# A change to a kernel

A Trainium2 kernel in raw Bass. Each change is traced through the code before it is run; then its result is given, and at the end why.

## The inputs

From the reference program:

~~~python
kernel_name = 'mk_flamingo_gated_d1_seqx_r4_973ce6'
~~~

The reference program's inputs, by name, type and shape:

~~~text
x: float32 [32, 256, 256]
ctx_1024: float32 [32, 256, 256]
g_xattn: float32 [1]
g_ffn: float32 [1]
L0_xattn_Wq: float32 [256, 256]
L0_xattn_bq: float32 [256]
L0_xattn_Wk: float32 [256, 256]
L0_xattn_bk: float32 [256]
L0_xattn_Wv: float32 [256, 256]
L0_xattn_bv: float32 [256]
L0_xattn_Wo: float32 [256, 256]
L0_xattn_bo: float32 [256]
L0_ffn_kernel: bfloat16 [256, 256]
L0_ffn_input_scale: float32 [1]
L0_ffn_kernel_scale: float32 [1]
L0_ffn_bias: bfloat16 [256]
~~~

## The kernel

This version passes the check below. Parts that the changes do not touch are left out, as marked.

~~~python
from contextlib import ExitStack
import concourse.bass as bass
from concourse import mybir
ALU = mybir.AluOpType
ACT = mybir.ActivationFunctionType
AX = mybir.AxisListType
BF16 = mybir.dt.bfloat16
F32 = mybir.dt.float32
I32 = mybir.dt.int32
P = 128
NB = 32
TOK = 256
E = 256
D = 16
NJ = E // D
EC = E // P
TT = TOK // P
TOPK = 64
GH = 8
GT = 2 * GH
RING = 4
OPS = 3
MASKS = 4
PARTS = 3
SPLITS = 96
EPS = 1e-5
BIG = 3.0e38
DROP = 2.0 ** 100
Q_LEVELS = (0, 0, 1, 1, 0, 2)
K_LEVELS = (0, 1, 0, 1, 2, 0)
ROUNDS = TOPK // 8
FINAL = 2 * GT + 9
GUIDES = 4
AIM = 60.5
WINDOW = 8
START = 0.25
SLOPE = 0.0040 / 2
NO_POINT = 1000.0
QUARTER = GT // GUIDES
MIX_LAG = 2
BANKS = 3
SIGNS = 3
JUNK = 4
def at(count):
    return max(count, 0) if isinstance(count, int) else count
def head_of(g, n):
    return 4 * (n % 4) + 2 * g + n // 4
def sign_buffer(phase, r, n):
    return (GH * (GUIDES * (phase + 1) + r) + n) % SIGNS
def earlier(b, p, u, g, n, lag, before):
    if n >= lag:
        return b, p, u, g, n - lag
    if before:
        return (b, p, u, 0, n + GH - lag) if g else (b - 1, 1 - p, (u - 1) % OPS, 1, n + GH - lag)
    return None
def build(nc, x, ctx_in, g_x, g_f, Wq, bq, Wk, bk, Wv, bv, Wo, bo, fk, s_in, s_k, fb, out):
    with ExitStack() as stack:
        def sb(name, shape, dt=F32):
            return stack.enter_context(nc.sbuf_tensor(name, shape, dt))
        def ps(name, shape, dt=F32):
            return stack.enter_context(nc.psum_tensor(name, shape, dt))
        def sem(name):
            return stack.enter_context(nc.semaphore(name))
# ... lines 64 to 74 left out
        v_aug = [sb(f"v_aug{p}", [P, 2 * NJ, 2 * D]) for p in range(2)]
        score_sb = sb("score_sb", [P, RING, GT, TOK])
        mx = sb("mx", [P, RING, GT])
        top = sb("top", [P, 2 * GT])
        topT = sb("topT", [P, 2 * GT])
        top_rest = sb("top_rest", [P, 2 * GT])
        parts = sb("parts", [P, PARTS, 2 * GT], BF16)
        thr = sb("thr", [P, RING, GT])
        max8 = sb("max8", [P, 8])
        X = [sb(f"X{k}", [P, 2, GT]) for k in range(RING)]
        A = [sb(f"A{k}", [P, 2, GT]) for k in range(2)]
        B = [sb(f"B{k}", [P, 2, GT]) for k in range(2)]
        AB = sb("AB", [P, 2, GT])
# ... lines 88 to 119 left out
        bv_row = sb("bv_row", [1, E])
        unfit = sb("unfit", [P, MASKS, 2, TOK], BF16)
        pT_sb = sb("pT_sb", [P, 2, 2 * TOK])
        o_sb = sb("o_sb", [P, NJ, 4 * D])
# ... lines 124 to 137 left out
        fbias_sb = masked[:, 2, :].bitcast(BF16).rearrange("p (t e) -> p t e", e=E)
        w_raw = score_sb[:, RING - 1, 0:EC, :]
        wT = [sb(f"wT{k}", [P, EC, E]) for k in range(4)]
        b_col = sb("b_col", [P, 3, EC])
# ... lines 142 to 218 left out
        s_step = sem("selection_steps")
        s_sel = sem("selected")
        s_P = sem("masks_ready")
        s_T = sem("exponents_in_psum")
        s_PT = sem("probs_ready")
        s_top = sem("maxima_gathered")
# ... lines 225 to 251 left out
        def carry(eng):
            eng.sem_inc(s_carrier, 1)
# ... lines 254 to 256 left out
        QK_MOVES = len(Q_LEVELS) * 16
        O_MOVES = (EC + 1) * 16
        V_MOVES = NJ * 16
        M_MOVES = 4 * PARTS * 16
        q_scr = nc.dram_tensor("q_scr", (3, E, TOK), BF16).ap()
        k_scr = nc.dram_tensor("k_scr", (3, E, TOK), BF16).ap()
        v_scr = nc.dram_tensor("v_scr", (TOK, E), F32).ap()
        o_scr = nc.dram_tensor("o_scr", (2 * D, NJ, TOK), F32).ap()
        r_scr = nc.dram_tensor("r_scr", (NJ, TOK), F32).ap()
        CONSTANTS = 34 + OPS
        def one_run(ap):
            return ap.rearrange("j (a k) -> (j a) k", k=NJ * TOK // P)
        def one(ap, b):
            return ap[bass.ds(b, 1)].rearrange("b p t e -> p (b t) e")
        def schedule(eng, batch):
            for b in range(4):
                batch(b, b % 2, b % OPS, lambda d, b=b: 0 <= b + d < NB)
            with eng.Fori(4, NB - 4, 2 * OPS) as start:
                i = nc.s_assert_within(start, 4, NB - 4 - 2 * OPS,
                                       skip_runtime_bounds_check_because="the loop's last start is one stride below its end")
                for k in range(2 * OPS):
                    batch(i + k, k % 2, (4 + k) % OPS, lambda d: True)
            for b in range(NB - 4, NB):
                batch(b, b % 2, b % OPS, lambda d, b=b: 0 <= b + d < NB)
        block = stack.enter_context(nc.Block())
        @block.sync
        def _(sp):
            def load_front(b):
                sp.wait_ge(s_xn[0], at(b))
                carry(sp)
                sp.dma_start(x_in[:], one(x_dram, b)).then_inc(s_x, 16)
                sp.wait_ge(s_ct, at(b))
                carry(sp)
                sp.dma_start(ctx_sb[:], one(ctx_dram, b)).then_inc(s_ctx, 16)
# ... lines 291 to 308 left out
            def store_values(b):
                sp.wait_ge(s_pv, b + 1)
                carry(sp)
                sp.wait_ge(s_va, at(V_MOVES * b))
                carry(sp)
                sp.dma_start(v_scr.rearrange("(t p) e -> p t e", p=P), proj[2][:]).then_inc(s_vd, 16)
            def move_values(b, p):
                sp.wait_ge(s_PV, at(16 * (b - 1)))
                carry(sp)
                sp.wait_ge(s_vd, 16 * (b + 1))
                carry(sp)
                with nc.allow_non_contiguous_dma(reason="one key row of a head is 64 bytes"):
                    by_block = v_scr.rearrange("(h t) (j d) -> j t h d", t=D, d=D)
                    for j in range(NJ):
                        c, rows = j // 8, D * (j % 8)
                        sp.dma_start(v_aug[p][rows:rows + D].rearrange("t (h c) d -> t c h d", c=2)[:, c, :, 0:D],
                                     by_block[j]).then_inc(s_va, 16)
            def move_maxima(b, u):
                sp.wait_ge(s_pk, 5 * b + 5)
                carry(sp)
                sp.wait_ge(s_T, at(16 * (b - OPS + 1)))
                carry(sp)
                for k in range(PARTS):
                    row = qs[u][SPLITS + k:SPLITS + k + 1].rearrange("o h (a c j) t -> o c (h a) (j t)", a=2, c=4)
                    for c in range(4):
                        sp.dma_start(row[:, c], parts[32 * c:32 * c + 32, k, :]).then_inc(s_mr, 16)
# ... lines 335 to 364 left out
            def store(b, p):
                sp.wait_ge(s_res, b + 1)
                carry(sp)
                sp.dma_start(one(out_dram, b), x_res[p][:]).then_inc(s_out, 16)
                sp.wait_ge(s_out, 16 * (b + 1))
                carry(sp)
# ... lines 371 to 408 left out
        def _(pool):
# ... lines 410 to 459 left out
            def front_layernorm(b):
                pool.wait_ge(s_ft, at(b))
                layernorm(b, 0, x_in, xn_sb)
# ... lines 463 to 484 left out
            def operands_by_head(b, u, k):
                pool.wait_ge((s_qm, s_km)[k], QK_MOVES * (b + 1))
                carry(pool)
                pool.wait_ge(s_T, at(16 * (b - OPS + 1)))
                carry(pool)
                nc.gpsimd.tensor_copy((qs, ks)[k][u][0:SPLITS].rearrange("d h j t -> d j h t"),
                                      rows[:].rearrange("d j (h t) -> d j h t", t=D)).then_inc((s_qh, s_kh)[k], 1)
            def gather_maxima(b, p):
                pool.wait_ge(s_copied, 16 * b + 16)
                carry(pool)
                nc.gpsimd.tensor_copy(top[:].rearrange("p (a g j) -> p g a j", a=4, j=2),
                                      mx[:, 2 * p:2 * p + 2, :].rearrange("p s (c a j) -> p (s c) a j", c=2, j=2)).then_inc(s_top, 1)
# ... lines 497 to 511 left out
            def normalise_attention(b, p):
                pool.wait_ge(s_xr, 16 * (b + 1))
                for t in range(TT):
                    ins = nc.gpsimd.tensor_tensor(x_res[p][:, t, :], x_res[p][:, t, :], bo_row[:], ALU.add)
                ins.then_inc(s_xg, 1)
                pool.wait_ge(s_rb, 16 * EC * (b + 1))
                pool.wait_ge(s_Om, O_MOVES * (b + 1))
                nc.gpsimd.tensor_tensor(attT[:], attT[:], recT[:], ALU.mult).then_inc(s_norm, 1)
            def second_layernorm(b, p):
                pool.wait_ge(s_y, at(b))
                carry(pool)
                layernorm(b, 1, x_res[p], xb_sb)
            def round_tokens(b):
                pool.wait_ge(s_mg, b + 1)
                nc.gpsimd.tensor_tensor(ysum_sb, y_sb[:], magic_sb[:], ALU.add).then_inc(s_add, 1)
                pool.wait_ge(s_add, b + 1)
                pool.wait_ge(s_qt, at(b))
                nc.gpsimd.tensor_tensor(xq_sb[:], ysum_sb, magic_sb[:], ALU.subtract).then_inc(s_q, 1)
# ... lines 530 to 562 left out
        def _(pe):
# ... lines 564 to 573 left out
            def transpose_tokens(b):
                pe.wait_ge(s_xn[0], b + 1)
                pe.wait_ge(s_pv, at(b))
                for c in range(EC):
                    for t in range(TT):
                        ins = nc.tensor.transpose(ps_a[:, c * TOK + t * P:c * TOK + t * P + P],
                                                  xn_sb[:, t, c * P:c * P + P], ident[:])
                ins.then_inc(s_ft, 1)
            def transpose_context(b):
                pe.wait_ge(s_ctx, 16 * b + 16)
                pe.wait_ge(s_fe, 2 * b + 1)
                for c in range(EC):
                    for t in range(TT):
                        ins = nc.tensor.transpose(ps_a[:, c * TOK + t * P:c * TOK + t * P + P],
                                                  ctx_sb[:, t, c * P:c * P + P], ident[:])
                ins.then_inc(s_ct, 1)
            def project(b, k, quantised):
                if k == 0:
                    pe.wait_ge(s_fe, 2 * b + 2)
                else:
                    pe.wait_ge(s_pe, 2 * b + 1)
                    pe.wait_ge(s_qe, at(quantised))
                src = (xT, cT)[k]
                for oc in range(EC):
                    for ic in range(EC):
                        ins = nc.tensor.matmul(ps_a[:, oc * TOK:(oc + 1) * TOK], wT[k][:, ic, oc * P:oc * P + P],
                                               src[:, ic, :], start=(ic == 0), stop=(ic == EC - 1))
                ins.then_inc(s_fp, 1)
            def project_values(b, updated):
                pe.wait_ge(s_pe, 2 * b + 2)
                pe.wait_ge(s_x1, at(updated))
                for t in range(TT):
                    for ic in range(EC):
                        nc.tensor.matmul(ps_a[:, t * E:(t + 1) * E], cT[:, ic, t * P:(t + 1) * P], wT[2][:, ic, :],
                                         start=(ic == 0), stop=False)
                    ins = nc.tensor.matmul(ps_a[:, t * E:(t + 1) * E], ones_r[:], bv_row[:], start=False, stop=True)
                ins.then_inc(s_fv, 1)
            def scores(b, u, g, n, read=None):
                H = 16 * b + GH * g + n
# ... lines 613 to 617 left out
                if read is not None:
                    pe.wait_ge(s_load, 2 * read + 1)
                for jh in range(2):
                    ins = nc.tensor.matmul(ps_s[:, n % 2, jh * TOK:(jh + 1) * TOK],
                                           qs[u][0:SPLITS, h, 8 * jh:8 * jh + 8, :].rearrange("d j t -> d (j t)"),
                                           ks[u][0:SPLITS, h, :, :].rearrange("d j t -> d (j t)"), start=True, stop=True)
                ins.then_inc(s_S, 1)
            def transpose_thresholds(i, slot, r):
                pe.wait_ge(s_thr, GUIDES * i + r + 1)
                pe.wait_ge(s_crd, GUIDES * i + r)
                nc.tensor.transpose(ps_xt, X[slot][:, 0, :], ident[:]).then_inc(s_xt, 1)
            def scores_by_key(u, g, n, bank):
                h = head_of(g, n)
                for kc in range(2):
                    nc.tensor.matmul(ps_t[:, bank, kc * TOK:(kc + 1) * TOK],
                                     ks[u][0:SPLITS, h, 8 * kc:8 * kc + 8, :].rearrange("d j t -> d (j t)"),
                                     qs[u][0:SPLITS, h, :, :].rearrange("d j t -> d (j t)"), start=(kc == 0), stop=False,
                                     skip_group_check=True)
            def less_thresholds(i, r, n, bank):
                if n == 0:
                    pe.wait_ge(s_mx, GUIDES * i + r + 1)
                both_chunks = minus_x[:].rearrange("t (o q) -> t o q", o=1).to_broadcast([GT, 2, P])
                for jh in range(2):
                    ins = nc.tensor.matmul(ps_t[:, bank, :].rearrange("p (c j q) -> p c j q", c=2, j=2)[:, :, jh, :],
                                           identb[0:GT, 2 * n + jh:2 * n + jh + 1].to_broadcast([GT, P]), both_chunks,
                                           start=False, stop=(jh == 1), skip_group_check=True)
                ins.then_inc(s_R, 1)
            def tally(i, par, r, n, buf):
                pe.wait_ge(s_G, GUIDES * GH * i + GH * r + n + 1)
                for jh in range(2):
                    for kc in range(2):
                        ins = nc.tensor.matmul(ps_cnt[par][:, 2 * n + jh:2 * n + jh + 1],
                                               sign[:, buf, kc * TOK + jh * P:kc * TOK + jh * P + P], ones_b[:],
                                               start=(kc == 0), stop=(kc == 1))
                if n == GH - 1:
                    ins.then_inc(s_cnt, 1)
            def exponents(b, p, u, g, n, bank, drained):
                H = 16 * b + GH * g + n
                h = head_of(g, n)
                if g == 0 and n == 0:
                    pe.wait_ge(s_mr, M_MOVES * (b + 1))
                pe.wait_ge(s_P, H + 1)
                if drained:
                    pe.wait_ge(s_PT, at(H))
                for kc in range(2):
                    nc.tensor.matmul(ps_t[:, bank, kc * TOK:(kc + 1) * TOK],
                                     ks[u][:, h, 8 * kc:8 * kc + 8, :].rearrange("d j t -> d (j t)"),
                                     qs[u][:, h, :, :].rearrange("d j t -> d (j t)"), start=True, stop=False)
                    for jh in range(2):
                        ins = nc.tensor.matmul(ps_t[:, bank, kc * TOK + jh * P:kc * TOK + jh * P + P],
                                               unfit[:, n % MASKS, jh, kc * P:kc * P + P], dropb[:], start=False, stop=(jh == 1))
                ins.then_inc(s_T, 1)
            def exponent_taken(b, p, u, g, n):
                pe.wait_ge(s_PT, 16 * b + GH * g + n + 1)
# ... lines 672 to 703 left out
            def mix(b, p, u, g, n):
                H = 16 * b + GH * g + n
# ... lines 706 to 717 left out
            def out_project(b, fed, projected):
                pe.wait_ge(s_norm, b + 1)
                pe.wait_ge(s_f, at(fed))
                pe.wait_ge(s_pe, projected)
                for t in range(TT):
                    for c in range(EC):
                        ins = nc.tensor.matmul(ps_a[:, t * E:(t + 1) * E], attT[:, c, t * P:t * P + P], wT[3][:, c, :],
                                               start=(c == 0), stop=(c == EC - 1))
                ins.then_inc(s_op, 1)
            def ffn_transposes(b, projected, valued, updated):
                pe.wait_ge(s_q, b + 1)
                pe.wait_ge(s_pe, projected)
                pe.wait_ge(s_pv, valued)
                pe.wait_ge(s_x1, at(updated))
                for c in range(EC):
                    for t in range(TT):
                        ins = nc.tensor.transpose(ps_xb[:, c * TOK + t * P:c * TOK + t * P + P],
                                                  xq_sb[:, t, c * P:c * P + P], identb[:])
                ins.then_inc(s_qt, 1)
            def ffn_matmul(b, projected):
                pe.wait_ge(s_qe, b + 1)
                pe.wait_ge(s_kq, 1)
                pe.wait_ge(s_pe, projected)
                for t in range(TT):
                    for c in range(EC):
                        ins = nc.tensor.matmul(ps_a[:, t * E:(t + 1) * E], xqT[:, c, t * P:t * P + P], kq_sb[:, c, :],
                                               start=(c == 0), stop=(c == EC - 1))
                ins.then_inc(s_fm, 1)
            def sum_unsure(i, copied):
                pe.wait_ge(s_copied, copied)
                pe.wait_ge(s_flag, i + 1)
                nc.tensor.matmul(ps_uns, ones_c[:], unsure_b[:], start=True, stop=True).then_inc(s_fsum, 1)
# ... lines 750 to 764 left out
            def batch(b, p, u, has):
                for g in range(2):
                    phase = (2 * u + g) % BANKS
                    mb, mp, mu, mg = (b - 1, 1 - p, (u - 1) % OPS, 1) if g == 0 else (b, p, u, 0)
                    mixes = g == 1 or has(-1)
                    guided = g == 0 or has(1)
                    cb, cp, cu, cg = (b, p, u, 1) if g == 0 else (b + 1, 1 - p, (u + 1) % OPS, 0)
                    def lagged(n):
                        return earlier(mb, mp, mu, mg, n, MIX_LAG, has(-1)) if mixes else None
                    for r in range(GUIDES):
                        first, second = lagged(2 * r), lagged(2 * r + 1)
                        last = None
                        if mixes and (r or has(-1)):
                            last = earlier(mb, mp, mu, mg, 2 * r, MIX_LAG + 1, has(-1)) if r else None
                        if mixes and r == 0 and has(-1):
                            last = earlier(mb, mp, mu, mg, 0, MIX_LAG + 1, True)
                        middle = None
                        if r == 0 and mixes:
                            middle = lambda: sum_unsure(2 * mb + mg, 16 * (b + 1) + GH * g + 1 if has(1) else 16 * NB)
                        if guided:
                            count_round(cb, cp, cu, cg, r, phase, first, second, last, middle)
# ... lines 786 to 809 left out
                            mix(*first)
                        if second:
                            mix(*second)
                        for k in (2 * r + 2, 2 * r + 3):
                            if k < GH and has(1):
                                scores(b + 1, (u + 1) % OPS, g, k, 2 * b + g - 1 if k == 2 and mixes else None)
                            if k >= GH and g == 0 and has(1):
                                scores(b + 1, (u + 1) % OPS, 1, k - GH)
                            if k >= GH and g == 1 and has(2):
                                scores(b + 2, (u + 2) % OPS, 0, k - GH)
                        if r < GUIDES - 1 and guided:
                            transpose_thresholds(2 * cb + cg, 2 * cp + cg, r + 1)
                        if r == GUIDES - 1 and has(1):
                            transpose_thresholds(2 * (b + 1) + g, 2 * (1 - p) + g, 0)
            schedule(pe, batch)
            LAST = (NB - 1) % OPS
            for n in range(GH + MIX_LAG):
                if n == 0:
                    sum_unsure(2 * NB - 1, 16 * NB)
                if n >= MIX_LAG:
                    h = NB - 1, 1, LAST, 1, n - MIX_LAG
                else:
                    h = NB - 1, 1, LAST, 0, GH + n - MIX_LAG
                exponents(*h, n % BANKS, True)
                mix(*h)
                if n == 3:
                    ffn_transposes(NB - 3, 2 * NB, NB, NB - 2)
                if n == 5:
                    ffn_matmul(NB - 3, 2 * NB)
                if n == 7:
                    out_project(NB - 2, NB - 2, 2 * NB)
            for b in (NB - 2, NB - 1):
                if b == NB - 1:
                    out_project(b, NB - 1, 2 * NB)
                ffn_transposes(b, 2 * NB, NB, b + 1)
                ffn_matmul(b, 2 * NB)
        @block.scalar
        def _(act):
            for k in range(4):
                act.wait_ge(s_wps, k + 1)
                nc.scalar.copy(wT[k][:].rearrange("p c e -> p (c e)"), ps_a[:]).then_inc(s_wev, 1)
            act.wait_ge(s_small, 16 * 11)
            nc.scalar.activation(tg[:], gates[:], ACT.Tanh).then_inc(s_tanh, 1)
            def evacuate_tokens(b):
                act.wait_ge(s_ft, b + 1)
                act.wait_ge(s_fp, at(2 * b - 1))
                nc.scalar.copy(xT[:].rearrange("p c t -> p (c t)"), ps_a[:]).then_inc(s_fe, 1)
            def evacuate_context(b):
                act.wait_ge(s_ct, b + 1)
                act.wait_ge(s_fp, at(2 * b))
                act.wait_ge(s_fv, at(b))
                nc.scalar.copy(cT[:].rearrange("p c t -> p (c t)"), ps_a[:]).then_inc(s_fe, 1)
            def evacuate_projection(b, k):
                act.wait_ge(s_fp, 2 * b + k + 1)
                act.wait_ge(s_sp, at(10 * (b - 1) + 5 + 5 * k))
                for c in range(EC):
                    ins = nc.scalar.activation(proj[k][:, c, :], ps_a[:, c * TOK:(c + 1) * TOK], ACT.Identity,
                                               bias=b_col[:, k, c:c + 1], scale=(D ** -0.5 if k == 0 else 1.0))
                ins.then_inc(s_pe, 1)
            def evacuate_values(b):
                act.wait_ge(s_fv, b + 1)
                act.wait_ge(s_vd, at(16 * b))
                nc.scalar.copy(proj[2][:].rearrange("p t e -> p (t e)"), ps_a[:]).then_inc(s_pv, 1)
            def negate_thresholds(i, r):
                act.wait_ge(s_xt, GUIDES * i + r + 1)
                nc.scalar.activation(minus_x[:], ps_xt, ACT.Copy, scale=-1.0).then_inc(s_mx, 1)
            def signs(i, r, n, buf, bank):
                act.wait_ge(s_R, GUIDES * GH * i + GH * r + n + 1)
                nc.scalar.activation(sign[:, buf, :], ps_t[:, bank, :], ACT.Sign).then_inc(s_G, 1)
            def final_counts(i, slot, t):
                if t == 0:
                    act.wait_ge(s_fin, FINAL * i + 1)
                if t % JUNK == 0:
                    act.wait_ge(s_fc, 4 * i + t // 4)
                ins = nc.scalar.activation(act_junk[:, t % JUNK, :], score_sb[:, slot, t, :], ACT.Sign, scale=-1.0,
                                           bias=X[slot][:, 0, t:t + 1], accum_out=final_count[:, t:t + 1])
                if t % 4 == 3:
                    ins.then_inc(s_fc, 1)
            def masks_of(i, slot, n):
                H = GH * i + n
                act.wait_ge(s_sel, i + 1)
                act.wait_ge(s_T, at(H - MASKS + 1))
                for jh in range(2):
                    t = 2 * n + jh
                    ins = nc.scalar.activation(unfit[:, n % MASKS, jh, :], score_sb[:, slot, t, :], ACT.Relu, scale=-1.0,
                                               bias=thr[:, slot, t:t + 1])
                ins.then_inc(s_P, 1)
            def exps(b, p, u, g, n, bank):
                H = 16 * b + GH * g + n
                act.wait_ge(s_T, H + 1)
                act.wait_ge(s_PV, at(H - 1))
                nc.scalar.activation(pT_sb[:, n % 2, :], ps_t[:, bank, :], ACT.Exp).then_inc(s_PT, 1)
            def evacuate_mixed(b, g, half):
                if g == 0 and half == 0:
                    act.wait_ge(s_od, at(64 * b))
                act.wait_ge(s_PV, 16 * b + 8 * g + 4 * half + 4)
                q = 2 * g + half
                nc.scalar.copy(o_sb[:, :, D * q:D * q + D],
                               ps_o[:, half * TOK:(half + 1) * TOK].rearrange("p (j t) -> p j t", t=D)).then_inc(s_O, 1)
            def evacuate_quantised(b):
                act.wait_ge(s_qt, b + 1)
                act.wait_ge(s_fm, at(b))
                nc.scalar.copy(xqT[:].rearrange("p c t -> p (c t)"), ps_xb).then_inc(s_qe, 1)
            def evacuate_ffn(b):
                act.wait_ge(s_fm, b + 1)
                act.wait_ge(s_fb, at(b))
                nc.scalar.activation(f_sb[:].rearrange("p t e -> p (t e)"), ps_a[:], ACT.Copy, scale=oscl[:]).then_inc(s_f, 1)
            act.wait_ge(s_init, 3)
            act.wait_ge(s_id, CONSTANTS)
            for b in range(2):
                evacuate_tokens(b)
                evacuate_context(b)
                evacuate_projection(b, 0)
                evacuate_projection(b, 1)
                evacuate_values(b)
            def round_of_signs(i, r, phase, i_final, final_slot, first, second, mixed):
                bank = [(phase + r + k) % BANKS for k in range(GH + 2)]
                if i is not None:
                    negate_thresholds(i, r)
                for n in range(GH):
                    if i is not None:
                        signs(i, r, n, sign_buffer(phase, r, n), bank[n if n < 4 else n + 1])
                    if n == 3 and first:
                        exps(*first, bank[4])
                    if n == 3 and mixed:
                        evacuate_mixed(*mixed)
                    if n == 7 and second:
                        exps(*second, bank[9])
                    if n % 2 and i_final is not None:
                        final_counts(i_final, final_slot, 4 * r + n // 2)
            def batch(b, p, u, has):
                for g in range(2):
                    phase = (2 * u + g) % BANKS
                    mb, mp, mu, mg = (b - 1, 1 - p, (u - 1) % OPS, 1) if g == 0 else (b, p, u, 0)
                    mixes = g == 1 or has(-1)
                    guided = g == 0 or has(1)
                    def lagged(n):
                        return earlier(mb, mp, mu, mg, n, MIX_LAG, has(-1)) if mixes else None
                    for r in range(GUIDES):
                        mixed = None
                        if r == 3 and mixes:
                            mixed = mb, mg, 0
                        if r == 1 and mixes and has(-1):
                            mixed = (b - 1, g, 1)
                        round_of_signs(2 * b + g + 1 if guided else None, r, phase, 2 * b + g, 2 * p + g,
                                       lagged(2 * r), lagged(2 * r + 1), mixed)
                        if mixes:
                            masks_of(2 * mb + mg, 2 * mp + mg, 2 * r)
                            masks_of(2 * mb + mg, 2 * mp + mg, 2 * r + 1)
                        if has(2) and (g, r) == (0, 0):
                            evacuate_tokens(b + 2)
                        if has(2) and (g, r) == (0, 1):
                            evacuate_context(b + 2)
                        if has(2) and (g, r) == (0, 2):
                            evacuate_projection(b + 2, 0)
                        if has(-3) and (g, r) == (0, 3):
                            evacuate_quantised(b - 3)
                        if has(-3) and (g, r) == (1, 1):
                            evacuate_ffn(b - 3)
                        if has(2) and (g, r) == (1, 0):
                            evacuate_projection(b + 2, 1)
                        if has(2) and (g, r) == (1, 3):
                            evacuate_values(b + 2)
            for r in range(GUIDES):
                round_of_signs(0, r, BANKS - 1, None, None, None, None, None)
            schedule(act, batch)
            LAST = (NB - 1) % OPS
            for n in range(GH + MIX_LAG):
                if n >= MIX_LAG:
                    h = NB - 1, 1, LAST, 1, n - MIX_LAG
                else:
                    h = NB - 1, 1, LAST, 0, GH + n - MIX_LAG
                if n < GH:
                    masks_of(2 * NB - 1, RING - 1, n)
                exps(*h, n % BANKS)
                if n == 1:
                    evacuate_mixed(NB - 1, 0, 1)
                if n == 5:
                    evacuate_mixed(NB - 1, 1, 0)
                if n == 5:
                    evacuate_quantised(NB - 3)
                if n == 7:
                    evacuate_ffn(NB - 3)
            evacuate_mixed(NB - 1, 1, 1)
            for b in (NB - 2, NB - 1):
                evacuate_quantised(b)
                evacuate_ffn(b)
        @block.vector
        def _(dve):
            def moments(b, k, src):
                dve.wait_ge(s_xn[k], at(b))
                for t in range(TT):
                    nc.vector.bn_stats(stat6[k][:, t, :], src[:, t, :]).then_inc(s_bn[k], 1)
                dve.wait_ge(s_bn[k], at(TT * b + TT))
                carry(dve)
                for t in range(TT):
                    ins = nc.vector.bn_aggr(mv[k][:, t, :], stat6[k][:, t, :])
                ins.then_inc(s_mv[k], 1)
            def front_moments(b):
                dve.wait_ge(s_x, 16 * (b + 1))
                moments(b, 0, x_in)
            front_moments(0)
            dve.wait_ge(s_small, 16 * 11)
            nc.vector.tensor_scalar(b_col[:, 0, :], b_col[:, 0, :], D ** -0.5, None, ALU.mult).then_inc(s_init, 1)
            nc.vector.tensor_tensor(oscl[:], scl[:, 0:1], scl[:, 1:2], ALU.mult).then_inc(s_init, 1)
            dve.wait_ge(s_tanh, 1)
            nc.vector.tensor_scalar(bo_row[:], bo_row[:], tg[:, 0:1], None, ALU.mult).then_inc(s_init, 1)
            nc.vector.reciprocal(rscl[:], scl[:]).then_inc(s_init, 1)
            dve.wait_ge(s_init, 4)
            def exponent(dst, src):
                return nc.vector.tensor_scalar(dst.bitcast(I32), src.bitcast(I32), 0x7F800000, None, ALU.bitwise_and)
            def magnitude(dst, src):
                return nc.vector.tensor_scalar(dst.bitcast(I32), src.bitcast(I32), 0x7FFFFFFF, None, ALU.bitwise_and)
            def magic(dst):
                return nc.vector.tensor_scalar(dst, dst, 2.0 ** -6, 1.5 * 2.0 ** 20, ALU.max, ALU.mult)
            def link(ins, value):
                ins.then_inc(s_init, 1)
                dve.wait_ge(s_init, at(value))
            link(nc.vector.tensor_scalar(y_sb[:], fk_sb[:], rscl[:, 1:2], None, ALU.mult), 5)
            link(exponent(magic_sb[:], y_sb[:]), 6)
            link(magic(magic_sb[:]), 7)
            link(nc.vector.tensor_tensor(set_sb, y_sb[:], magic_sb[:], ALU.add), 8)
            link(nc.vector.tensor_tensor(y_sb[:], set_sb, magic_sb[:], ALU.subtract), 9)
            link(magnitude(yabs_sb, y_sb[:]), 10)
            link(nc.vector.tensor_scalar(set_sb, yabs_sb, 448.0, 3.0e38, ALU.is_gt, ALU.mult), 11)
            link(nc.vector.tensor_scalar(set_sb, set_sb, 3.0e38, None, ALU.mult), 12)
            link(nc.vector.tensor_tensor(magic_sb[:], set_sb, set_sb, ALU.subtract), 13)
            nc.vector.tensor_tensor(kq_sb[:], y_sb[:], magic_sb[:], ALU.add).then_inc(s_kq, 1)
            dve.wait_ge(s_kq, 1)
            def copy_scores(i, slot, n, jh):
                H = GH * i + n
                if jh == 0:
                    dve.wait_ge(s_S, H + 1)
                    dve.wait_ge(s_P, at(H - RING * GH + 1))
                t = 2 * n + jh
                ins = nc.vector.tensor_scalar(score_sb[:, slot, t, :], ps_s[:, n % 2, jh * TOK:(jh + 1) * TOK], 0.0, None, ALU.add, ALU.max, accum_out=mx[:, slot, t:t + 1])
                if jh == 1:
                    ins.then_inc(s_copied, 1)
            def start_thresholds(i, slot):
                x = X[slot]
                dve.wait_ge(s_copied, GH * i + GH)
                carry(dve)
                dve.wait_ge(s_thr, at(GUIDES * i))
                carry(dve)
                nc.vector.tensor_scalar(x[:, 0, :], mx[:, slot, :], START, None, ALU.mult).then_inc(s_thr, 1)
                nc.vector.memset(A[slot % 2][:], NO_POINT)
                nc.vector.memset(B[slot % 2][:], -NO_POINT).then_inc(s_t0, 1)
                dve.wait_ge(s_t0, i + 1)
                carry(dve)
            def update_thresholds(i, slot, r):
                x = X[slot]
                lo_side, hi_side = A[slot % 2], B[slot % 2]
# ... lines 1062 to 1095 left out
                yield
                dve.wait_ge(s_upd, 4)
                nc.vector.tensor_tensor(chord[:], chord[:], product[:], ALU.mult).then_inc(s_upd, 1)
                yield
                dve.wait_ge(s_upd, 5)
                nc.vector.tensor_tensor(chord[:], lo_side[:, 0, :], chord[:], ALU.subtract).then_inc(s_upd, 1)
                yield
                dve.wait_ge(s_upd, 6)
                ins = nc.vector.copy_predicated(x[:, 0, :], both[:], chord[:])
                if r < GUIDES - 1:
                    ins.then_inc(s_thr, 1)
                    dve.sem_clear(s_upd)
                else:
                    ins.then_inc(s_upd, 1)
                    yield
                    dve.wait_ge(s_upd, 7)
                    dve.sem_clear(s_upd)
            def final_tiles(i, slot, q):
                tiles = range(q * QUARTER, (q + 1) * QUARTER)
                base = FINAL * i + 2 * QUARTER * q + (q > 0)
                dve.wait_ge(s_fin, base)
                carry(dve)
                if q == 0:
                    nc.vector.tensor_copy(following[:, :, 0], X[slot][:, 0, :]).then_inc(s_fin, 1)
                    base += 1
                for k, t in enumerate(tiles):
                    nc.vector.scalar_tensor_tensor(masked[:, k, :], score_sb[:, slot, t, :], X[slot][:, 0, t:t + 1],
                                                   score_sb[:, slot, t, :], ALU.is_le, ALU.mult).then_inc(s_fin, 1)
                yield
                dve.wait_ge(s_fin, base + QUARTER)
                carry(dve)
                for k, t in enumerate(tiles):
                    nc.vector.max(following[:, t, 1:], masked[:, k, :]).then_inc(s_fin, 1)
            def final_thresholds(i, slot):
                base = FINAL * i + 2 * GT + 1
                dve.wait_ge(s_fc, 4 * i + 4)
                carry(dve)
                dve.wait_ge(s_fin, base)
                carry(dve)
                nc.vector.tensor_tensor(s65[:], following[:, :, 1], X[slot][:, 0, :], ALU.is_ge).then_inc(s_fin, 1)
                yield
                dve.wait_ge(s_fin, base + 1)
                nc.vector.scalar_tensor_tensor(s64[:], s65[:], 4.0 * TOK, final_count[:],
                                               ALU.mult, ALU.add).then_inc(s_fin, 1)
                counts = s64[:].rearrange("p (t o) -> p t o", o=1).to_broadcast([P, GT, WINDOW])
                places = ranks[:].rearrange("p (o r) -> p o r", o=1).to_broadcast([P, GT, WINDOW])
                yield
                dve.wait_ge(s_fin, base + 2)
                nc.vector.tensor_tensor(place[:], counts, places, ALU.is_equal).then_inc(s_fin, 1)
                yield
                dve.wait_ge(s_fin, base + 3)
                nc.vector.tensor_tensor(pick[:], place[:], following[:, :, 0:WINDOW], ALU.mult).then_inc(s_fin, 1)
                nc.vector.tensor_tensor(pick65[:], place[:], following[:, :, 1:1 + WINDOW], ALU.mult).then_inc(s_fin, 1)
                yield
                dve.wait_ge(s_fin, base + 5)
                nc.vector.tensor_reduce(s64[:], pick[:], AX.X, ALU.add).then_inc(s_fin, 1)
                nc.vector.tensor_reduce(s65[:], pick65[:], AX.X, ALU.add).then_inc(s_fin, 1)
                yield
                dve.wait_ge(s_fin, base + 7)
                nc.vector.tensor_copy(thr[:, slot, :], s64[:]).then_inc(s_fin, 1)
                nc.vector.scalar_tensor_tensor(unsure_b[:], s65[:], 0.0, s64[:], ALU.max, ALU.is_ge).then_inc(s_flag, 1)
            def select_tile(slot, t):
                s = score_sb[:, slot, bass.ds(t, 1), :].rearrange("p o k -> p (o k)")
                rest_of = work[:, 0, :]
                by_token = "p (j t) -> p t j"
                nc.vector.tensor_scalar(thr[:, slot, bass.ds(t, 1)], thr[:, slot, bass.ds(t, 1)], 0.0, -0.5,
                                        ALU.mult, ALU.add)
                nc.vector.tensor_copy(rest_of.rearrange("p (t j) -> p t j", t=D), s.rearrange(by_token, t=D)).then_inc(s_step, 1)
                for r in range(ROUNDS):
                    dve.wait_ge(s_step, 2 * r + 1)
                    nc.vector.max(max8[:], rest_of).then_inc(s_step, 1)
                    dve.wait_ge(s_step, 2 * r + 2)
                    nc.vector.match_replace(rest_of, max8[:], rest_of, -BIG).then_inc(s_step, 1)
                dve.wait_ge(s_step, 2 * ROUNDS + 1)
                nc.vector.tensor_scalar(s.rearrange(by_token, t=D), rest_of.rearrange("p (t j) -> p t j", t=D),
                                        -BIG / 2, -1.0, ALU.is_gt, ALU.mult).then_inc(s_step, 1)
                dve.wait_ge(s_step, 2 * ROUNDS + 2)
                dve.sem_clear(s_step)
            def read_unsure(i):
                dve.wait_ge(s_fsum, i + 1)
                carry(dve)
                nc.vector.tensor_scalar(unsure_f[:, 0:GT], ps_uns, 0.0, None, ALU.add, ALU.add,
                                        accum_out=unsure_f[:, GT:GT + 1]).then_inc(s_load, 1)
            def convert_unsure(i):
                dve.wait_ge(s_load, 2 * i + 1)
                carry(dve)
                nc.vector.tensor_copy(unsure_i[:], unsure_f[:, GT:GT + 1]).then_inc(s_load, 1)
            def settle(i, slot, masked_free):
                dve.wait_ge(s_fin, masked_free)
                carry(dve)
                dve.wait_ge(s_load, 2 * i + 2)
                carry(dve)
                total = dve.value_load(unsure_i[0:1, 0:1], min_val=0, max_val=GT * P)
                with dve.If(total > 0):
                    done = [0]
                    def step(ins):
                        done[0] += 1
                        ins.then_inc(s_step, 1)
                        dve.wait_ge(s_step, done[0])
                    step(nc.vector.tensor_scalar(marked[:, 0:GT], unsure_f[:, 0:GT], 0.0, None, ALU.is_gt, ALU.add,
                                                 accum_out=marked[:, GT:GT + 1]))
                    step(nc.vector.tensor_tensor(marked[:, 0:GT], marked[:, 0:GT], numbers[:], ALU.mult))
                    step(nc.vector.max(listed[:, 0:8], marked[:, 0:GT]))
                    step(nc.vector.match_replace(unsure_f[:, 0:GT], listed[:, 0:8], marked[:, 0:GT], 0.0))
                    step(nc.vector.max(listed[:, 8:16], unsure_f[:, 0:GT]))
                    step(nc.vector.tensor_copy(listed_i[:, 0:GT], listed))
                    step(nc.vector.tensor_copy(listed_i[:, GT:GT + 1], marked[:, GT:GT + 1]))
                    dve.sem_clear(s_step)
                    tiles = dve.value_load(listed_i[0:1, GT:GT + 1], min_val=1, max_val=GT)
                    with dve.Fori(0, tiles) as k:
                        t = dve.value_load(listed_i[0:1, bass.ds(k, 1)], min_val=1, max_val=GT)
                        select_tile(slot, t - 1)
                dve.sem_inc(s_sel, 1)
            def transpose_maxima(b):
                dve.wait_ge(s_top, b + 1)
                dve.wait_ge(s_pk, at(5 * b))
                nc.vector.transpose(topT[:], top[:]).then_inc(s_topT, 1)
            def invert(b):
                dve.wait_ge(s_Om, O_MOVES * (b + 1))
                dve.wait_ge(s_rd, at(16 * b))
                nc.vector.reciprocal(rec_sb[:], den_sb[:]).then_inc(s_rec, 1)
            def update_residual(b, p):
                dve.wait_ge(s_op, b + 1)
                dve.wait_ge(s_xg, b + 1)
                for t in range(TT):
                    ins = nc.vector.scalar_tensor_tensor(x_res[p][:, t, :], ps_a[:, t * E:(t + 1) * E], tg[:, 0:1],
                                                         x_res[p][:, t, :], ALU.mult, ALU.add)
                ins.then_inc(s_x1, 1)
                dve.wait_ge(s_x1, b + 1)
                moments(b, 1, x_res[p])
            def prepare_rounding(b, masked_free):
                dve.wait_ge(s_xn[1], b + 1)
                dve.wait_ge(s_q, at(b))
                nc.vector.tensor_scalar(y_sb[:], xb_sb[:], rscl[:, 0:1], None, ALU.mult).then_inc(s_y, 1)
                dve.wait_ge(s_y, b + 1)
                exponent(magic_sb[:], y_sb[:]).then_inc(s_yb, 1)
                dve.wait_ge(s_yb, b + 1)
                magic(magic_sb[:]).then_inc(s_mg, 1)
                dve.wait_ge(s_fin, masked_free)
                magnitude(yabs_sb, y_sb[:]).then_inc(s_nan, 1)
                dve.wait_ge(s_nan, 5 * b + 1)
                nc.vector.tensor_reduce(rowmax[:], yabs_sb, AX.X, ALU.max).then_inc(s_nan, 1)
                dve.wait_ge(s_nan, 5 * b + 2)
                nc.vector.tensor_scalar(nanrow[:], rowmax[:], 464.0, 3.0e38, ALU.is_gt, ALU.mult).then_inc(s_nan, 1)
                dve.wait_ge(s_nan, 5 * b + 3)
                nc.vector.tensor_scalar(nanrow[:], nanrow[:], 3.0e38, None, ALU.mult).then_inc(s_nan, 1)
                dve.wait_ge(s_nan, 5 * b + 4)
                nc.vector.tensor_tensor(rowmax[:], nanrow[:], nanrow[:], ALU.subtract).then_inc(s_nan, 1)
            def finish(b, p, masked_free):
                dve.wait_ge(s_f, b + 1)
                dve.wait_ge(s_fin, masked_free)
                dve.wait_ge(s_nan, 5 * b + 5)
                for t in range(TT):
                    ins = nc.vector.scalar_tensor_tensor(fbias_sb[:, t, :], f_sb[:, t, :], rowmax[:, t:t + 1], fb_row[:],
                                                         ALU.add, ALU.add)
                ins.then_inc(s_fb, 1)
                dve.wait_ge(s_fb, b + 1)
                nc.vector.scalar_tensor_tensor(x_res[p][:], fbias_sb, tg[:, 1:2], x_res[p][:],
                                               ALU.mult, ALU.add).then_inc(s_res, 1)
                dve.wait_ge(s_res, b + 1)
                carry(dve)
            front_moments(1)
            for i in range(2):
                for n in range(GH):
                    copy_scores(i, i, n, 0)
                    copy_scores(i, i, n, 1)
                if i == 0:
                    start_thresholds(0, 0)
            for r in range(GUIDES):
                if r == GUIDES - 1:
                    start_thresholds(1, 1)
                for _ in update_thresholds(0, 0, r):
                    pass
                if r == 1:
                    front_moments(2)
            def batch(b, p, u, has):
                for g in range(2):
                    i = 2 * b + g
                    slot = 2 * p + g
                    ahead = (slot + 1) % RING
                    fresh = (slot + 2) % RING
                    mixed = (slot - 1) % RING
                    mixes = g == 1 or has(-1)
                    guided = g == 0 or has(1)
                    for r in range(GUIDES):
                        finals = final_tiles(i, slot, r)
                        next(finals)
                        if has(1):
                            copy_scores(i + 2, fresh, 2 * r, 0)
                            copy_scores(i + 2, fresh, 2 * r, 1)
                        if r == 0 and mixes:
                            read_unsure(i - 1)
                        next(finals, None)
                        if r == 0 and mixes:
                            convert_unsure(i - 1)
                        if has(1):
                            copy_scores(i + 2, fresh, 2 * r + 1, 0)
                            copy_scores(i + 2, fresh, 2 * r + 1, 1)
                        if r == 0 and mixes:
                            settle(i - 1, mixed, FINAL * i + 2 * QUARTER + 1)
                        last = r == GUIDES - 1
                        if last and has(1):
                            start_thresholds(i + 2, fresh)
                        steps = update_thresholds(i + 1, ahead, r) if guided else iter(())
                        ending = final_thresholds(i, slot) if last else iter(())
                        for _ in ending:
                            next(steps, None)
                        for _ in steps:
                            pass
                        if (g, r) == (0, 0):
                            transpose_maxima(b)
                        if has(-3) and (g, r) == (0, 0):
                            prepare_rounding(b - 3, FINAL * i + 2 * QUARTER + 1)
                        if has(-2) and (g, r) == (0, 0):
                            invert(b - 2)
                        if has(-3) and (g, r) == (1, 1):
                            finish(b - 3, 1 - p, FINAL * i + 4 * QUARTER + 1)
                        if has(-2) and (g, r) == (1, 2):
                            update_residual(b - 2, p)
                        if has(3) and (g, r) == (1, 2):
                            front_moments(b + 3)
            schedule(dve, batch)
            read_unsure(2 * NB - 1)
            convert_unsure(2 * NB - 1)
            settle(2 * NB - 1, RING - 1, FINAL * 2 * NB)
            dve.wait_ge(s_fin, FINAL * 2 * NB)
            prepare_rounding(NB - 3, FINAL * 2 * NB)
            invert(NB - 2)
            finish(NB - 3, 1, FINAL * 2 * NB)
            update_residual(NB - 2, 0)
            prepare_rounding(NB - 2, FINAL * 2 * NB)
            invert(NB - 1)
            finish(NB - 2, 0, FINAL * 2 * NB)
            update_residual(NB - 1, 1)
            prepare_rounding(NB - 1, FINAL * 2 * NB)
            finish(NB - 1, 1, FINAL * 2 * NB)
INS = ['x', 'ctx_1024', 'g_xattn', 'g_ffn', 'L0_xattn_Wq', 'L0_xattn_bq', 'L0_xattn_Wk', 'L0_xattn_bk', 'L0_xattn_Wv',
       'L0_xattn_bv', 'L0_xattn_Wo', 'L0_xattn_bo', 'L0_ffn_kernel', 'L0_ffn_input_scale', 'L0_ffn_kernel_scale',
       'L0_ffn_bias']
def kernel(**inputs):
    import numpy as _np
    import concourse.bacc as _bacc
    from concourse import mybir as _mybir
    from concourse.bass_utils import run_bass_kernel_spmd as _run
    nc = _bacc.Bacc("TRN2", target_bir_lowering=False, num_devices=1)
    arrays, args = {}, []
    for name in INS:
        a = _np.ascontiguousarray(inputs[name])
        arrays[f"in_{name}"] = a
        args.append(nc.dram_tensor(f"in_{name}", a.shape, _mybir.dt.from_np(a.dtype), kind="ExternalInput").ap())
    args.append(nc.dram_tensor("out_0", (NB, TOK, E), F32, kind="ExternalOutput").ap())
    build(nc, *args)
    r = _run(nc, [arrays], core_ids=[0])
    return r.results[0]["out_0"]
~~~

## The check

Each version is built for the chip and then run in the instruction-level simulator with its race detector on. The run must end, and the outputs must be finite and agree with the reference within bounds. A version can fail by a data race, a semaphore race, a deadlock, NaN or inf, wrong values, a read of memory that it has not written, or a refusal by the build. The simulator fills memory that was never written with NaN and refuses most reads of bytes that still belong to an earlier tile.

## Change 1, to the kernel above

~~~diff
--- before.py
+++ after.py
@@ -885,15 +885,6 @@
                                            bias=X[slot][:, 0, t:t + 1], accum_out=final_count[:, t:t + 1])
                 if t % 4 == 3:
                     ins.then_inc(s_fc, 1)
-            def masks_of(i, slot, n):
-                H = GH * i + n
-                act.wait_ge(s_sel, i + 1)
-                act.wait_ge(s_T, at(H - MASKS + 1))
-                for jh in range(2):
-                    t = 2 * n + jh
-                    ins = nc.scalar.activation(unfit[:, n % MASKS, jh, :], score_sb[:, slot, t, :], ACT.Relu, scale=-1.0,
-                                               bias=thr[:, slot, t:t + 1])
-                ins.then_inc(s_P, 1)
             def exps(b, p, u, g, n, bank):
                 H = 16 * b + GH * g + n
                 act.wait_ge(s_T, H + 1)
@@ -953,9 +944,6 @@
                             mixed = (b - 1, g, 1)
                         round_of_signs(2 * b + g + 1 if guided else None, r, phase, 2 * b + g, 2 * p + g,
                                        lagged(2 * r), lagged(2 * r + 1), mixed)
-                        if mixes:
-                            masks_of(2 * mb + mg, 2 * mp + mg, 2 * r)
-                            masks_of(2 * mb + mg, 2 * mp + mg, 2 * r + 1)
                         if has(2) and (g, r) == (0, 0):
                             evacuate_tokens(b + 2)
                         if has(2) and (g, r) == (0, 1):
@@ -979,8 +967,6 @@
                     h = NB - 1, 1, LAST, 1, n - MIX_LAG
                 else:
                     h = NB - 1, 1, LAST, 0, GH + n - MIX_LAG
-                if n < GH:
-                    masks_of(2 * NB - 1, RING - 1, n)
                 exps(*h, n % BANKS)
                 if n == 1:
                     evacuate_mixed(NB - 1, 0, 1)
@@ -1171,6 +1157,15 @@
                                         -BIG / 2, -1.0, ALU.is_gt, ALU.mult).then_inc(s_step, 1)
                 dve.wait_ge(s_step, 2 * ROUNDS + 2)
                 dve.sem_clear(s_step)
+            def masks_of(i, slot, n):
+                H = GH * i + n
+                dve.wait_ge(s_T, at(H - MASKS + 1))
+                carry(dve)
+                for jh in range(2):
+                    t = 2 * n + jh
+                    ins = nc.vector.tensor_scalar(unfit[:, n % MASKS, jh, :], score_sb[:, slot, t, :], thr[:, slot, t:t + 1], None,
+                                                  ALU.is_lt)
+                ins.then_inc(s_P, 1)
             def read_unsure(i):
                 dve.wait_ge(s_fsum, i + 1)
                 carry(dve)
@@ -1293,6 +1288,9 @@
                             copy_scores(i + 2, fresh, 2 * r + 1, 1)
                         if r == 0 and mixes:
                             settle(i - 1, mixed, FINAL * i + 2 * QUARTER + 1)
+                        if mixes:
+                            masks_of(i - 1, mixed, 2 * r)
+                            masks_of(i - 1, mixed, 2 * r + 1)
                         last = r == GUIDES - 1
                         if last and has(1):
                             start_thresholds(i + 2, fresh)
@@ -1318,6 +1316,8 @@
             read_unsure(2 * NB - 1)
             convert_unsure(2 * NB - 1)
             settle(2 * NB - 1, RING - 1, FINAL * 2 * NB)
+            for n in range(GH):
+                masks_of(2 * NB - 1, RING - 1, n)
             dve.wait_ge(s_fin, FINAL * 2 * NB)
             prepare_rounding(NB - 3, FINAL * 2 * NB)
             invert(NB - 2)
~~~

### Trace

1. The diff, in order:
   - ACT `masks_of` removed: it wrote `unfit`, read `score_sb` and `thr`, waited on `s_sel` and `s_T`, incremented `s_P`.
   - ACT `batch`: the two calls per round removed.
   - ACT tail: the call `masks_of(2 * NB - 1, RING - 1, n)`, interleaved with `exps`, removed.
   - DVE `masks_of` added: waits on `s_T`, carrier increment, two `tensor_scalar` with `ALU.is_lt` into `unfit`, increments `s_P`.
   - DVE `batch`: two calls per round, after `settle` and before `start_thresholds` and `update_thresholds`.
   - DVE tail: a loop of eight `masks_of(2 * NB - 1, RING - 1, n)` between `settle` and `prepare_rounding(NB - 3, ...)`.

2. Do the values keep their meaning? Before, `unfit` was relu(thr − score), positive exactly where score < thr; now it is 1.0 there. It is multiplied by `dropb`, whose fill is left out; `DROP` is 2^100. For a tile settled by `select_tile`, `thr` becomes −0.5, and the row is −1.0 for the unselected and 0 for the selected keys, so `is_lt` marks the unselected. A factor of 1.0 is no weaker than a small relu difference. The meaning holds.

3. Is the instruction legal? Input fp32 SBUF, a [P,1] fp32 SBUF scalar, output bf16 SBUF, all starting at partition 0. The Trainium skill says that VectorE can read a [P,1] operand per partition. No PSUM write is involved. Closed.

4. Does `masks_of` on DVE see a finished `thr` without the `s_sel` wait? The skill warns that program order alone does not make a same-engine read after write safe on VectorE. `final_thresholds(i-1)` raises `s_fin` by 8 from its base FINAL·(i−1)+33, so the `thr` copy brings it to FINAL·i, with FINAL = 41. `final_tiles(i, slot, 0)` begins with `dve.wait_ge(s_fin, base)`, base = FINAL·i. In a settled tile `select_tile` ends with `dve.wait_ge(s_step, 2 * ROUNDS + 2)`. Both writers are covered by waits before the masks.

5. Slots and trips. ACT used slot 2·mp+mg. For g=0, p=0 that is 3, and `mixed` = (0−1)%4 = 3; for g=0, p=1 both are 1; for g=1 both are 2p. Group i handles i−1 in both versions. The first trip with masks is i=1, masking group 0.

6. Can `copy_scores` overwrite rows still being read, now that ACT no longer produces `s_P`? `copy_scores(i + 2, ...)` waits for `s_P` ≥ 8(i+2)+n−32+1 = 8(i−2)+n+1, the masks of group i−2, issued on DVE during group i−1. ACT's `final_counts` also reads those rows, but `final_thresholds` waits `dve.wait_ge(s_fc, 4 * i + 4)` for the group concerned. Both readers are ordered before the overwrite.

7. Is `unfit` protected both ways? PE `exponents` waits `pe.wait_ge(s_P, H + 1)`; DVE waits `s_T` ≥ H−3, so exponent head H−4 has finished with buffer n%4. Ordered. Parts of PE's `batch` and `count_round` are left out, so whether some PE access leaned on `s_P` to know ACT's progress cannot be read there.

8. Does the new DVE wait block in steady state? In round r of group i the second mask needs `s_T` ≥ 8(i−1)+2r+1−3 = 8(i−1)+2r−2, so exponents through head 2r−3 of group i−1. With `MIX_LAG` = 2 the PE handles heads 2r−4 and 2r−3 in round r−1. Just before, DVE copied score heads 2r and 2r+1; the PE issues those after the mixes of round r−1, as `mix(*first)`, `mix(*second)` and then `scores` stand. Thus those exponents are already behind. For a middle trip, i=20, r=2: `s_T` ≥ 154 is needed, head 153, which is PE round 1. No cycle shows here.

9. Does the tail block? NB = 32. PE tail trip n takes head H = 502+n: n=0 gives 16·31+6 = 502, n=2 gives 504, n=3 gives 505. After trip 3's `exponents` and `mix` comes:
   `if n == 3: ffn_transposes(NB - 3, 2 * NB, NB, NB - 2)`
   That is b=29, so it waits `pe.wait_ge(s_q, b + 1)`, 30. At that point `s_T` is at most 506.

10. Who gives `s_q` its 30th increment? Pool's `round_tokens(29)`, which first waits `pool.wait_ge(s_mg, b + 1)`, 30. `s_mg` is incremented once per `prepare_rounding`. In DVE's `batch` that call is `prepare_rounding(b - 3, ...)`, so b=31 reaches only 28. Number 29 is the tail's `prepare_rounding(NB - 3, FINAL * 2 * NB)`, which now stands after the eight masks.

11. Can all eight tail masks complete before that? Group 63 has H = 504+n and needs `s_T` ≥ 501+n:
   - n=0: 501; n=1: 502; n=2: 503; n=3: 504; n=4: 505; n=5: 506.
   - n=6: H=510 needs 507, the exponent of head 506.
   Head 506 is PE tail trip n=4, after `ffn_transposes(NB - 3, ...)`. Up to n=5 every wait can be met; n=6 cannot.

12. Could any other path free it? `s_T` is raised only by `exponents`, on the PE, whose queue is stopped at its wait for `s_q` = 30. `s_q` needs `s_mg` = 30, and DVE is stopped at `s_T` ≥ 507 before it. The cycle is PE → Pool → DVE → PE, with the counts fixed on every schedule. Previously ACT held the mask waits, and DVE went from `settle` straight to `prepare_rounding(29)`, so `s_q` could arrive while ACT waited.

13. Weighing. The operand, the values, the slots and the orderings in steps 2 to 8 close on printed lines. An unseen race before the tail is possible only through left-out lines. The tail cycle is certain: DVE stops at mask n=6 of group 63, PE at `ffn_transposes(29)`, Pool at `round_tokens(29)`. The forecast is that the version hangs near the end of the run.

Verdict before the run: it deadlocks (chance of passing: 3 in 100).

### Result

The version deadlocked.

~~~text
DeadlockException: Deadlock detected!
simulate(): machine quiescent with 6 timeline(s) still parked — deadlock:
  Core 0: PL waits for DVE, DVE waits for PE, PE waits for PL.
  The program has branches, so an instruction said to be still to come may never run.
  Core 0: PL is stuck at I-3718 (TensorTensor, kernel.py:526): magic_ready (Sem174) is 29 and must be >= 30. DVE I-35269 (TensorScalarPtr, kernel.py:1010) would add 1, but comes 9 instructions after I-35255, where DVE is stuck; 2 more instructions would add to it.
  Core 0: DVE is stuck at I-35255 (EventSemaphore, just before kernel.py:1166): exponents_in_psum (Sem155) is 506 and must be >= 507. PE I-17730 (Matmult, kernel.py:667) would add 1, but comes 12 instructions after I-17717, where PE is stuck; 5 more instructions would add to it.
  Core 0: PE is stuck at I-17717 (EventSemaphore, just before kernel.py:734): quantised (Sem177) is 29 and must be >= 30. PL I-3721 (TensorTensor, kernel.py:529) would add 1, but comes 2 instructions after I-3718, where PL is stuck; 2 more instructions would add to it.
  Core 0: ACT is stuck at I-22925 (EventSemaphore, just before kernel.py:892): exponents_in_psum (Sem155) is 506 and must be >= 507. PE I-17730 (Matmult, kernel.py:667) would add 1, but comes 12 instructions after I-17717, where PE is stuck; 5 more instructions would add to it.
  ... the rest is left out
~~~

## Trying a fix

Steps 9 to 12 found this cycle: PE at `quantised` 29 of 30, PL at `magic_ready` 29 of 30, DVE at `exponents_in_psum` 506 of 507. The repair must issue `prepare_rounding(NB - 3, ...)` before tail mask 6; placing it before the loop keeps all masks on DVE.

~~~diff
--- before.py
+++ after.py
@@ -1317,8 +1317,8 @@
             convert_unsure(2 * NB - 1)
             settle(2 * NB - 1, RING - 1, FINAL * 2 * NB)
+            dve.wait_ge(s_fin, FINAL * 2 * NB)
+            prepare_rounding(NB - 3, FINAL * 2 * NB)
             for n in range(GH):
                 masks_of(2 * NB - 1, RING - 1, n)
-            dve.wait_ge(s_fin, FINAL * 2 * NB)
-            prepare_rounding(NB - 3, FINAL * 2 * NB)
             invert(NB - 2)
             finish(NB - 3, 1, FINAL * 2 * NB)
~~~

`s_mg` reaches 30 before any tail mask, so Pool can raise `s_q` to 30 and PE passes `ffn_transposes(29)`. Masks 6 and 7 need `s_T` 507 and 508, from PE trips 4 and 5, before `out_project(30)`, which needs the later `invert(30)`. Mask counts are unchanged. The remaining risk is a wait in left-out lines of `mix`, Pool or SP that needs `invert(30)` earlier, or a race late in the tail; both look unlikely. Chance of passing: 88 in 100.

The patched version passed the check.

The run confirms that the patched version builds, ends and matches the reference within the bounds, so the drain cycle is gone; it was not run on a chip. The patch cures the fault and keeps all masks on DVE. It gives up some freedom of order: the first tail masks now stand behind the waits of `prepare_rounding(NB - 3, ...)`, and `invert(NB - 2)` still stands behind all eight masks. The sentence that the repair must issue `prepare_rounding(NB - 3, ...)` before tail mask 6 was too narrow. The cycle also needs PE's order, so PE could instead issue the exponents of heads 506 and 507 before `ffn_transposes(NB - 3, ...)`; that order was not run.

## Why change 1 failed

The rule comes from the code: each queue keeps its order, so a wait can be met only if its missing increment does not lie behind another wait of the same cycle. Before the change, ACT held the tail mask waits, interleaved with `exps`, and DVE could reach `prepare_rounding(29)` meanwhile. A chip would hang too; the Trainium skill's page on debugging hangs names an unsatisfiable set of semaphore waits as a cause.

The trace in hindsight. Steps 9 to 12 decided the case, and step 11 gave the exact mask at which DVE stops; the run bore them out.

Step 2 rested on the unseen fill of `dropb`, and step 7 on left-out PE lines. Step 13 therefore claimed too much when it said that steps 2 to 8 close on printed lines. The patched version keeps the same `is_lt` masks and the same per-round calls, so its run in the simulator settles both doubts for this check. It also bears out step 8, part of whose issue order lies in `count_round`, whose definition is left out.

To carry over. When work that waits on another engine's progress moves to a different queue, recount the loop and also the code before and after it: for each moved wait, find the last count its producer can reach before the producer needs something queued behind that wait.
